# Re-timed software pipeline: the key/value pass and the order of stages in the query pass, on the tensor, scalar and vector engines

A Trainium2 kernel in raw Bass, reviewed for correctness before it was run.

## The reference

~~~python
import numpy as np
import jax
import jax.numpy as jnp
def _softmax(x, axis=-1):
    return jax.nn.softmax(x, axis=axis)
def _gelu(x):
    return jax.nn.gelu(x, approximate=True)
def _silu(x):
    return jax.nn.silu(x)
def _sigmoid(x):
    return jax.nn.sigmoid(x)
def _layernorm(x, axis=-1, eps=1e-05):
    m = jnp.mean(x, axis=axis, keepdims=True)
    v = jnp.var(x, axis=axis, keepdims=True)
    return (x - m) / jnp.sqrt(v + eps)
def _scatter_add(tgt, idx, src, axis=0):
    return tgt.at[idx].add(src)
def _segment_sum(src, seg, n):
    return jax.ops.segment_sum(src, seg, n)
kernel_name = 'mk_seq_postln_d1_jaxref_r8_e687d2'
def setup_inputs(seed: int=0):
    np.random.seed(seed)
    _w = jnp.asarray
    def _L0_attn_setup():
        import jax, jax.numpy as jnp
        import numpy as np
        DIM = 128
        HEADS = 16
        HEAD_DIM = DIM // HEADS
        FEAT = 32
        B, N = (4, 512)
        def _elu1(x):
            return jnp.where(x > 0, x + 1.0, jnp.exp(x))
        key = jax.random.key(seed)
        k_x, k_qkv, k_proj, k_wo, k_bo = jax.random.split(key, 5)
        x = jax.random.normal(k_x, (B, N, DIM), dtype=jnp.float32)
        w_qkv = jax.random.normal(k_qkv, (DIM, 3 * DIM), dtype=jnp.float32) * (1.0 / np.sqrt(DIM))
        proj_matrix = jax.random.normal(k_proj, (HEADS, HEAD_DIM, FEAT), dtype=jnp.float32) * (1.0 / np.sqrt(HEAD_DIM))
        w_out = jax.random.normal(k_wo, (DIM, DIM), dtype=jnp.float32) * (1.0 / np.sqrt(DIM))
        b_out = jax.random.normal(k_bo, (DIM,), dtype=jnp.float32) * 0.01
        return {'x': x, 'w_qkv': w_qkv, 'proj_matrix': proj_matrix, 'w_out': w_out, 'b_out': b_out}
    _L0_attn_in = _L0_attn_setup()
    def _L0_ffn_setup():
        import jax, jax.numpy as jnp
        import numpy as np
        B, S, H, F, E = (4, 256, 128, 512, 8)
        key = jax.random.key(seed)
        ks = jax.random.split(key, 8)
        s = 1.0 / np.sqrt(H)
        sf = 1.0 / np.sqrt(F)
        return {'x': jax.random.normal(ks[0], (B, S, H), jnp.float32), 'wr': jax.random.uniform(ks[1], (H, E), jnp.float32, -s, s), 'br': jax.random.uniform(ks[2], (E,), jnp.float32, -s, s), 'w1': jax.random.uniform(ks[3], (E, H, F), jnp.float32, -s, s), 'b1': jax.random.uniform(ks[4], (E, F), jnp.float32, -s, s), 'w2': jax.random.uniform(ks[5], (E, F, H), jnp.float32, -sf, sf), 'b2': jax.random.uniform(ks[6], (E, H), jnp.float32, -sf, sf)}
    _L0_ffn_in = _L0_ffn_setup()
    _d = {'L0_attn_x': _L0_attn_in['x'], 'L0_attn_w_qkv': _L0_attn_in['w_qkv'], 'L0_attn_proj_matrix': _L0_attn_in['proj_matrix'], 'L0_attn_w_out': _L0_attn_in['w_out'], 'L0_attn_b_out': _L0_attn_in['b_out'], 'L0_ffn_wr': _L0_ffn_in['wr'], 'L0_ffn_br': _L0_ffn_in['br'], 'L0_ffn_w1': _L0_ffn_in['w1'], 'L0_ffn_b1': _L0_ffn_in['b1'], 'L0_ffn_w2': _L0_ffn_in['w2'], 'L0_ffn_b2': _L0_ffn_in['b2']}
    _x0 = _d['L0_attn_x']
    _d['L0_attn_x'] = jax.random.normal(jax.random.fold_in(jax.random.key(seed), 1), (4, 1024, 128), dtype=_x0.dtype)
    del _x0
    return _d
def reference(L0_attn_x, L0_attn_w_qkv, L0_attn_proj_matrix, L0_attn_w_out, L0_attn_b_out, L0_ffn_wr, L0_ffn_br, L0_ffn_w1, L0_ffn_b1, L0_ffn_w2, L0_ffn_b2):
    def _L0_attn_ref(x, w_qkv, proj_matrix, w_out, b_out):
        import jax, jax.numpy as jnp
        import numpy as np
        DIM = 128
        HEADS = 16
        HEAD_DIM = DIM // HEADS
        FEAT = 32
        B, N = (4, 512)
        def _elu1(x):
            return jnp.where(x > 0, x + 1.0, jnp.exp(x))
        b, n, d = x.shape
        h, hd = (HEADS, HEAD_DIM)
        qkv = x @ w_qkv
        q, k, v = jnp.split(qkv, 3, axis=-1)
        to_heads = lambda t: t.reshape(b, n, h, hd).transpose(0, 2, 1, 3)
        q, k, v = (to_heads(q), to_heads(k), to_heads(v))
        q_proj = _elu1(jnp.einsum('bhnd,hdf->bhnf', q, proj_matrix))
        k_proj = _elu1(jnp.einsum('bhnd,hdf->bhnf', k, proj_matrix))
        kv = jnp.einsum('bhnf,bhnd->bhfd', k_proj, v)
        attn = jnp.einsum('bhnf,bhfd->bhnd', q_proj, kv)
        k_sum = k_proj.sum(axis=2)
        z = 1.0 / (jnp.einsum('bhnf,bhf->bhn', q_proj, k_sum) + 1e-08)
        attn = attn * z[..., None]
        out = attn.transpose(0, 2, 1, 3).reshape(b, n, d)
        return out @ w_out + b_out
    def _L0_ffn_ref(x, wr, br, w1, b1, w2, b2):
        import jax, jax.numpy as jnp
        import numpy as np
        B, S, H, F, E = (4, 256, 128, 512, 8)
        scores = jnp.einsum('bsh,he->bse', x, wr) + br
        expert_id = jnp.argmax(scores, axis=-1)
        h = jnp.einsum('bsh,ehf->ebsf', x, w1) + b1[:, None, None, :]
        h = jax.nn.gelu(h, approximate=False)
        y = jnp.einsum('ebsf,efh->ebsh', h, w2) + b2[:, None, None, :]
        one_hot = jax.nn.one_hot(expert_id, E, dtype=x.dtype)
        out = jnp.einsum('ebsh,bse->bsh', y, one_hot)
        return out
    x = L0_attn_x
    x = _layernorm(x + _L0_attn_ref(x, L0_attn_w_qkv, L0_attn_proj_matrix, L0_attn_w_out, L0_attn_b_out), axis=-1)
    x = _layernorm(x + _L0_ffn_ref(x, L0_ffn_wr, L0_ffn_br, L0_ffn_w1, L0_ffn_b1, L0_ffn_w2, L0_ffn_b2), axis=-1)
    return x
_drawn_inputs = setup_inputs
def setup_inputs(seed=0):
    import zlib
    import numpy as np
    out = dict(_drawn_inputs(seed))
    spreads = {}
    factors = {'L0_ffn_b1': 3.144}
    for name, (base, spread) in spreads.items():
        noise = np.random.default_rng([zlib.crc32(name.encode()), seed]).standard_normal(out[name].shape)
        drawn = base * np.exp(spread * noise) if base else spread * noise
        out[name] = jnp.asarray(drawn.astype(out[name].dtype))
    for name, factor in factors.items():
        out[name] = (out[name] * factor).astype(out[name].dtype)
    return out
~~~

## The kernel before

This version passed the check below.

Parts that the change does not touch are left out, as marked.

~~~python
from contextlib import ExitStack
import concourse.bass as bass
from concourse import mybir
F32 = mybir.dt.float32
F32R = mybir.dt.float32r
BF16 = mybir.dt.bfloat16
I32 = mybir.dt.int32
U32 = mybir.dt.uint32
ALU = mybir.AluOpType
ACT = mybir.ActivationFunctionType
AX = mybir.AxisListType
ENG = mybir.EngineType
P = 128
LN_EPS = 1e-5
DEN_EPS = 1e-8
def build(nc, x, w_qkv, proj, w_out, b_out, wr, br, w1, b1, w2, b2, out):
    B, N, D = x.shape
    H, HD, F = proj.shape
    E, _, FF = w1.shape
    T = B * N // P
    TB = N // P
    GT = 4
    G = T // GT
    NF = H * F
    C = NF // P
    HC = H // C
    CD = HC * HD
    FC = FF // P
    NT = T + E - 1
    CAP = B * N + P
    RW = D + 4
    NO_TOKEN = 1 << 20
    assert D == P and C * P == NF and GT * P == 512 and FF == 512 and E == 8
    x_rows = x.rearrange("b n d -> (b n) d")
    out_rows = out.rearrange("b n d -> (b n) d")
    x_groups = x_rows.rearrange("(g i p) d -> g p i d", i=GT, p=P)
    sorted_rows = nc.dram_tensor("sorted_rows", [E * CAP, RW], F32, kind="Internal").ap()
    ctx = ExitStack()
    with ctx:
        def sb(name, shape, dt=F32):
            return ctx.enter_context(nc.sbuf_tensor(name, shape, dt))
        def sem(name):
            return ctx.enter_context(nc.semaphore(name))
        pair = [ctx.enter_context(nc.psum_tensor(f"pair{i}", [P, 1024], F32)) for i in range(3)]
        bank = [pair[i // 2][:, (i % 2) * 512:(i % 2 + 1) * 512] for i in range(6)]
        bank += [ctx.enter_context(nc.psum_tensor(f"bank{i}", [P, 512], F32)) for i in range(6, 8)]
# ... lines 47 to 71 left out
        VB = 4
# ... lines 73 to 78 left out
        QB = 3
        XR = 4
# ... lines 81 to 120 left out
        XS = 12
        NY = 4
# ... lines 123 to 190 left out
        pick_ready = sem("pick_ready")
        next_ready = sem("next_ready")
        dest_ready = sem("dest_ready")
        scattered = [sem(f"scattered{i}") for i in range(XR)]
        tab_step = sem("tab_step")
        padded = sem("padded")
        xs_loaded = [sem(f"xs_loaded{i}") for i in range(XS)]
        xs_turned = sem("xs_turned")
        xsT_high = sem("xsT_high")
        xsT_low = sem("xsT_low")
        hid_pre = sem("hid_pre")
        hid_ready = sem("hid_ready")
        hid_turned = sem("hid_turned")
        hT_ready = sem("hT_ready")
        y_pre = sem("y_pre")
        yx_ready = sem("yx_ready")
        shift3_ready = sem("shift3_ready")
        res3_ready = sem("res3_ready")
        stats3_ready = sem("stats3_ready")
        mv3_ready = sem("mv3_ready")
        ve3_ready = sem("ve3_ready")
        rstd3_ready = sem("rstd3_ready")
        y_ready = sem("y_ready")
        stored = [sem(f"stored{i}") for i in range(NY)]
        TAB_STEPS = 15
        def reach(eng, s, count):
            if not isinstance(count, int) or count > 0:
                eng.wait_ge(s, count)
        def offset(eng, kind, table, t, most):
            return nc.values_load(table[0:1, t:t + 1], engines=(kind,), min_val=0, max_val=most,
                                  skip_runtime_bounds_check_because="made on the chip from counts that add up")
        def product(out, weights, moving, spans, stop=True):
            for w, m in ((0, 0), (0, 1), (1, 0)):
                for to, of in spans:
                    last = nc.tensor.matmul(out[:, to], weights[:, w, :], moving[:, m, of], start=(w + m == 0), stop=(w == 1))
            return last
        HALF = NF // 2
        kv_spans = [(slice(0, HALF), slice(0, HALF)), (slice(512, 512 + HALF + D), slice(HALF, NF + D))]
        keys = [pair[i][:, :].rearrange("p (a f) -> p a f", a=2)[:, :, 0:HALF] for i in range(3)]
        values = [pair[i][:, 512 + HALF:512 + HALF + D] for i in range(3)]
        kvT_part = [pair[i][:, HALF:512] for i in range(3)]
        kv_bank, xT_bank = bank[6], bank[7]
        def kvT_pair(b):
            return ((b + 1) * TB + 2) % 3 if b < B - 1 else 2
        kexp = qexp
        hid, hT = qfeat[:, 0, 0:2, :], qfeat[:, 0, 2:4, :]
        q_bank = [bank[0], bank[1], bank[2]]
        num_bank, den_bank = bank[3], bank[4]
        o_bank, t2_bank, s_bank = bank[5], bank[6], bank[7]
        BY_RELU = (0, 2)
        xs_bank = [bank[0], bank[1]]
        h_bank = [bank[2], bank[3]]
        hT_bank = [bank[4], bank[5]]
        y_bank = [bank[6], bank[7]]
        PASS2 = range(0, G + 3)
        block = ctx.enter_context(nc.Block())
        @block.sync
        def _(sp):
            sp.dma_start(wqkv_sb[:, :], w_qkv).then_inc(const_in, 16)
            sp.dma_start(proj_sb[:, :], proj.rearrange("h d f -> (h d) f")).then_inc(const_in, 16)
            sp.dma_start(xr[:, 0, :, :], x_groups[0]).then_inc(x_loaded[0], 16)
            sp.dma_start(xr[:, 1, :, :], x_groups[1]).then_inc(x_loaded[1], 16)
            sp.dma_start(wout_sb[:, :], w_out).then_inc(const_in, 16)
            sp.dma_start(bout_sb[:, :], b_out.rearrange("(a d) -> a d", a=1).to_broadcast([P, D])).then_inc(const_in, 16)
            sp.dma_start(wr_sb[:, :], wr).then_inc(const_in, 16)
            sp.dma_start(br_sb[:, :], br.rearrange("(a d) -> a d", a=1).to_broadcast([P, E])).then_inc(const_in, 16)
            w1_rows = w1.rearrange("e h f -> (e h) f")
            for i in range(2, max(G, E + 2)):
                if i < G:
                    sp.wait_ge(x_turned, (i - 1) * GT)
                    sp.dma_start(xr[:, i % 2, :, :], x_groups[i]).then_inc(x_loaded[i % 2], 16)
                if i - 2 < E:
                    e = i - 2
                    reach(sp, w1_ready, e - 1)
                    sp.dma_start(w1_raw[:, e % 2, :], w1_rows[e * P:(e + 1) * P, :]).then_inc(w1_loaded[e % 2], 16)
            sp.dma_start(w2_sb[:, :].rearrange("p (e c h) -> p e c h", e=E, c=FC),
                         w2.rearrange("e (c p) h -> p e c h", p=P)).then_inc(ffn_in, 16)
            b12 = b12_sb[:, :].rearrange("p (e f) -> p e f", e=E)
            sp.dma_start(b12[:, :, 0:FF], b1.unsqueeze(0).to_broadcast([P, E, FF])).then_inc(ffn_in, 16)
            sp.dma_start(b12[:, :, FF:FF + D], b2.unsqueeze(0).to_broadcast([P, E, D])).then_inc(ffn_in, 16)
            for g in range(G):
                reach(sp, res_ready, g - 1)
                sp.dma_start(xg[:, g % 2, :, :], x_groups[g]).then_inc(xg_loaded[g % 2], 16)
            sp.wait_ge(tab_step, TAB_STEPS)
            sp.wait_ge(pool_consts, 1)
            for e in range(E):
                at = sp.value_load(pad_at[0:1, e:e + 1], min_val=0, max_val=E * CAP - P)
# ... lines 278 to 383 left out
        def _(pe):
            mm = nc.tensor.matmul
            pe.wait_ge(pool_consts, 1)
            pe.wait_ge(const_in, 16 * 6)
            for i in range(2):
                nc.tensor.transpose(bank[0][:, i * P:(i + 1) * P], wqkv_sb[:, i * D:(i + 1) * D], ident[:, :]).then_inc(w_turned, 1)
            pe.wait_ge(w_turn_kept, 1)
            pe.wait_ge(proj_ready, 1)
            for i in (1, 0):
                mm(bank[1 + i][:, :], wT[:, i, :], proj_diag[:, :, :].rearrange("p h f -> p (h f)"),
                   start=True, stop=True).then_inc(w_feat_pre, 1)
            pe.wait_ge(w_high, 3)
            pe.wait_ge(w_low, 3)
            def turn(t):
                b = t // TB
                pe.wait_ge(x_loaded[(t // GT) % 2], 16 * (b + 1))
                reach(pe, xT_low, t)
                nc.tensor.transpose(xT_bank[:, 0:P], xr[:, (t // GT) % 2, t % GT, :], ident[:, :]).then_inc(x_turned, 1)
            def keys_values(t):
                pe.wait_ge(xT_high, t + 1)
                pe.wait_ge(xT_low, t + 1)
                reach(pe, k_done, t - 2)
                reach(pe, v_ready, t - 2)
                product(pair[t % 3], xT_all[:, :, t * P:(t + 1) * P], wkv_part, kv_spans).then_inc(kv_pre, 1)
            def add_kv(t):
                b = t // TB
                pe.wait_ge(k_done, t + 1)
                pe.wait_ge(v_ready, t + 1)
                if t % TB == 0:
                    reach(pe, kvT_kept, b)
                for a in range(2):
                    for k in range(C):
                        heads = slice(k * CD, (k + 1) * CD)
                        last = mm(kv_bank[heads, a * P:(a + 1) * P], ones_kv[:, :] if a else vals[:, t % VB, heads],
                                  kfeat[:, t % 2, k * P:(k + 1) * P],
                                  start=(t % TB == 0 and a == 0), stop=(t % TB == TB - 1), skip_group_check=True)
                last.then_inc(kv_added, 1)
            def turn_kv(b):
                pe.wait_ge(kvT_kept, b + 1)
                pe.wait_ge(k_done, min((b + 1) * TB, T))
                for a in range(2):
                    last = nc.tensor.transpose(kvT_part[kvT_pair(b)][:, a * P:(a + 1) * P], kvT[:, a * P:(a + 1) * P], ident[:, :])
                last.then_inc(kvT_turned, 1)
            for s in range(-3, T + 1):
                if s + 3 < T:
                    turn(s + 3)
                if s >= TB and s % TB == 0:
                    turn_kv(s // TB - 1)
                if 0 <= s + 2 < T:
                    keys_values(s + 2)
                if 0 <= s < T:
                    add_kv(s)
            def q_chunk(g, k):
                n = g * C + k
                reach(pe, q_done, n - QB + 1)
                product(q_bank[n % QB], wq_part[:, :, k * P:(k + 1) * P], xT_all[:, :, g * 512:(g + 1) * 512],
                        [(slice(0, 512), slice(0, 512))]).then_inc(q_pre, 1)
            def attend(g):
                b = g * GT // TB
                pe.wait_ge(q_done, C * (g + 1))
                pe.wait_ge(kv_kept, B)
                reach(pe, attnT_ready, g)
                for a in range(2):
                    for k in range(C):
                        heads = slice(k * CD, (k + 1) * CD)
                        at = (b * 2 + a) * D + k * CD
                        last = mm((den_bank, num_bank)[a == 0][heads, :], kv_diag[:, at:at + CD], qfeat[:, g % 2, k, :],
                                  start=True, stop=True, skip_group_check=True)
                last.then_inc(attn_pre, 1)
            def project(g):
                pe.wait_ge(attnT_ready, g + 1)
                reach(pe, res_ready, g)
                for i in range(GT):
                    last = mm(o_bank[:, i * P:(i + 1) * P], attnT[:, g % 2, i * P:(i + 1) * P], wout_sb[:, :],
                              start=True, stop=True)
                last.then_inc(out_pre, 1)
            def turn_x1(g):
                pe.wait_ge(x1_ready, g + 1)
                reach(pe, x1T_ready, g)
                for i in range(GT):
                    last = nc.tensor.transpose(t2_bank[:, i * P:(i + 1) * P], x1[:, g % XR, i, 0:D], ident[:, :])
                last.then_inc(x1_turned, 1)
            def scores(g):
                pe.wait_ge(x1T_ready, g + 1)
                reach(pe, next_ready, g)
                for i in range(GT):
                    last = mm(s_bank[:, i * E:(i + 1) * E], x1T[:, g % 2, i * P:(i + 1) * P], wr_sb[:, :],
                              start=True, stop=True)
                last.then_inc(score_pre, 1)
            def ranks(g):
                pe.wait_ge(onehot_ready, g + 1)
                slots = s_bank[:, 64:64 + (GT + 1) * E]
                mm(slots, before[:, :], onehot[:, :, :].rearrange("p i e -> p (i e)"), start=True, stop=False)
                for i in range(GT):
                    last = mm(s_bank[:, 64 + (i + 1) * E:64 + (GT + 1) * E], ones_bf[:, :],
                              onehot[:, i:i + 1, :].to_broadcast([P, GT - i, E]), start=False, stop=(i == GT - 1))
                last.then_inc(rank_pre, 1)
            for s in PASS2:
                if s < G:
                    q_chunk(s, 0)
                if 0 <= s - 3 < G:
                    turn_x1(s - 3)
                if s < G:
                    q_chunk(s, 1)
                if 0 <= s - 2 < G:
                    project(s - 2)
                if 0 <= s - 3 < G:
                    scores(s - 3)
                if s < G:
                    q_chunk(s, 2)
                if 0 <= s - 1 < G:
                    attend(s - 1)
                if s < G:
                    q_chunk(s, 3)
                if 0 <= s - 3 < G:
                    ranks(s - 3)
            pe.wait_ge(tab_step, TAB_STEPS)
            pe.wait_ge(ffn_in, 16 * 3)
            pe.wait_ge(w1_ready, E)
            pe.wait_ge(w1_high, E)
            w_at = {}
            def weights_of(t):
                w_at[t] = offset(pe, ENG.PE, w_tab, t, (E - 1) * FF)
            def turn(t):
                pe.wait_ge(xs_loaded[t % XS], 16 * (t // XS + 1))
                reach(pe, xsT_low, t - 1)
                nc.tensor.transpose(xs_bank[t % 2][:, 0:P], xs[:, t % XS, 0:D], ident[:, :]).then_inc(xs_turned, 1)
            def up(t):
                pe.wait_ge(xsT_high, t + 1)
                pe.wait_ge(xsT_low, t + 1)
                reach(pe, hid_ready, t - 1)
                product(h_bank[t % 2], xsT[:, t % 2, :, :], w1_part, [(slice(0, FF), bass.ds(w_at[t], FF))]).then_inc(hid_pre, 1)
            def turn_hidden(t):
                pe.wait_ge(hid_ready, t + 1)
                reach(pe, hT_ready, t - 1)
                for k in range(FC):
                    last = nc.tensor.transpose(hT_bank[t % 2][:, k * P:(k + 1) * P], hid[:, t % 2, k * P:(k + 1) * P], ident[:, :])
                last.then_inc(hid_turned, 1)
            def down(t):
                pe.wait_ge(hT_ready, t + 1)
                reach(pe, yx_ready, t - 1)
                for k in range(FC):
                    last = mm(y_bank[t % 2][:, 0:D], hT[:, t % 2, k * P:(k + 1) * P], w2_sb[:, bass.ds(w_at[t] + k * D, D)],
                              start=(k == 0), stop=(k == FC - 1))
                last.then_inc(y_pre, 1)
            for s in range(-2, NT + 1):
                if s + 2 < NT:
                    turn(s + 2)
                if 0 <= s + 1 < NT:
                    up(s + 1)
                if s + 2 < NT:
                    weights_of(s + 2)
                if 0 <= s < NT:
                    turn_hidden(s)
                if s >= 1:
                    down(s - 1)
        @block.scalar
        def _(act):
            a_ = nc.scalar
            a_.preload_act_table_set("natural_log_exp_and_others")
            act.wait_ge(w_turned, 2)
            a_.copy(wT[:, :, :].rearrange("p a b -> p (a b)"), bank[0][:, 0:2 * P]).then_inc(w_turn_kept, 1)
            a_.copy(wkv_part[:, 0, NF:NF + D], wqkv_sb[:, 2 * D:3 * D]).then_inc(w_high, 1)
            for i in (1, 0):
                act.wait_ge(w_feat_pre, 2 - i)
                a_.copy((wq_part, wkv_part)[i][:, 0, 0:NF], bank[1 + i][:, :]).then_inc(w_high, 1)
            act.wait_ge(pool_consts, 1)
            def keep_xT(t):
                act.wait_ge(x_turned, t + 1)
                a_.copy(xT_all[:, 0, t * P:(t + 1) * P], xT_bank[:, 0:P]).then_inc(xT_high, 1)
            def exp_keys(t):
                act.wait_ge(kv_pre, t + 1)
                reach(act, k_done, t - 2)
                e = kexp[:, t % 3, :].rearrange("p (a f) -> p a f", a=2)
                if t % 2:
                    a_.activation(e, keys[t % 3], ACT.Relu, bias=zero[:, :], scale=-1.0).then_inc(k_neg, 1)
                    act.wait_ge(k_neg, t // 2 + 1)
                    a_.activation(kexp[:, t % 3, :], kexp[:, t % 3, :], ACT.Exp, bias=zero[:, :], scale=-1.0).then_inc(k_exp, 1)
                else:
                    a_.activation(e, keys[t % 3], ACT.Exp).then_inc(k_exp, 1)
            def keep_values(t):
                reach(act, kv_added, t - VB + 1)
                a_.copy(vals[:, t % VB, :], values[t % 3]).then_inc(v_ready, 1)
            def keep_kvT(b):
                act.wait_ge(kv_added, (b + 1) * TB)
                reach(act, kvT_turned, b)
                a_.copy(kvT[:, :], kv_bank[:, 0:2 * P]).then_inc(kvT_kept, 1)
            for s in range(-3, T):
                if s + 3 < T:
                    keep_xT(s + 3)
                if s > 0 and s % TB == 0:
                    keep_kvT(s // TB - 1)
                if 0 <= s + 2 < T:
                    exp_keys(s + 2)
                    keep_values(s + 2)
            keep_kvT(B - 1)
            def exp_q(g, k):
                n = g * C + k
                act.wait_ge(q_pre, n + 1)
                reach(act, q_done, n - QB + 1)
                if k in BY_RELU:
                    a_.activation(qexp[:, n % QB, :], q_bank[n % QB][:, :], ACT.Relu, bias=zero[:, :], scale=-1.0).then_inc(q_neg, 1)
                    act.wait_ge(q_neg, g * len(BY_RELU) + BY_RELU.index(k) + 1)
                    a_.activation(qexp[:, n % QB, :], qexp[:, n % QB, :], ACT.Exp, bias=zero[:, :], scale=-1.0).then_inc(q_exp, 1)
                else:
                    a_.activation(qexp[:, n % QB, :], q_bank[n % QB][:, :], ACT.Exp).then_inc(q_exp, 1)
            def inverse(g):
                act.wait_ge(attn_pre, g + 1)
                reach(act, rden_ready, g - 1)
                a_.activation(den_inv[:, g % 2, :], den_bank[:, :], ACT.Ln, bias=den_eps[:, :]).then_inc(log_ready, 1)
                act.wait_ge(log_ready, g + 1)
                a_.activation(den_inv[:, g % 2, :], den_inv[:, g % 2, :], ACT.Exp, bias=zero[:, :], scale=-1.0).then_inc(inv_ready, 1)
            def layer_norm(g):
                par = g % 2
                act.wait_ge(shift_ready, g + 1)
                act.wait_ge(number_ready, g + 1)
                for i in range(GT):
                    last = a_.activation(x1[:, g % XR, i, 0:D], res[:, par, i, :], ACT.Identity,
                                         bias=shift[:, par, i:i + 1], scale=rstd[:, par, i:i + 1])
                last.then_inc(x1_ready, 1)
            def keep_x1T(g):
                act.wait_ge(x1_turned, g + 1)
                reach(act, score_pre, g - 1)
                a_.copy(x1T[:, g % 2, :], t2_bank[:, :]).then_inc(x1T_ready, 1)
            for s in PASS2:
                if s < G:
                    exp_q(s, 0)
                if 0 <= s - 3 < G:
                    keep_x1T(s - 3)
                if s < G:
                    exp_q(s, 1)
                    exp_q(s, 2)
                if 0 <= s - 1 < G:
                    inverse(s - 1)
                if s < G:
                    exp_q(s, 3)
                if 0 <= s - 2 < G:
                    layer_norm(s - 2)
            for s in range(-2, NT + 2):
                if s + 2 < NT:
                    t = s + 2
                    act.wait_ge(xs_turned, t + 1)
                    reach(act, hid_pre, t - 1)
                    a_.copy(xsT[:, t % 2, 0, :], xs_bank[t % 2][:, 0:P]).then_inc(xsT_high, 1)
                if 0 <= s < NT:
                    t = s
                    act.wait_ge(hid_turned, t + 1)
                    reach(act, y_pre, t - 1)
                    a_.activation(hT[:, t % 2, :], hT_bank[t % 2][:, :], ACT.Gelu).then_inc(hT_ready, 1)
                if s >= 2:
                    t = s - 2
                    act.wait_ge(shift3_ready, t + 1)
                    if t >= NY:
                        act.wait_ge(stored[t % NY], 16 * (t // NY))
                    a_.activation(y[:, t % NY, :], res3[:, t % 2, :], ACT.Identity, bias=shift3[:, t % 2, :],
                                  scale=rstd3[:, t % 2, :]).then_inc(y_ready, 1)
        @block.vector
        def _(dve):
            v = nc.vector
            dve.wait_ge(pool_consts, 1)
            dve.wait_ge(const_in, 16 * 6)
            v.tensor_tensor(proj_diag[:, :, :], proj_sb[:, :].unsqueeze(1).to_broadcast([P, H, F]),
                            head_mask[:, :].unsqueeze(2).to_broadcast([P, H, F]), ALU.mult).then_inc(proj_ready, 1)
            dve.wait_ge(w_high, 1)
            v.tensor_tensor(wkv_part[:, 1, NF:NF + D], wqkv_sb[:, 2 * D:3 * D], wkv_part[:, 0, NF:NF + D].bitcast(F32),
                            ALU.subtract).then_inc(w_low, 1)
            for i in (1, 0):
                dve.wait_ge(w_high, 3 - i)
                part = (wq_part, wkv_part)[i]
                v.tensor_tensor(part[:, 1, 0:NF], bank[1 + i][:, :], part[:, 0, 0:NF].bitcast(F32), ALU.subtract).then_inc(w_low, 1)
            def low_part(t):
                dve.wait_ge(xT_high, t + 1)
                v.tensor_tensor(xT_all[:, 1, t * P:(t + 1) * P], xT_bank[:, 0:P], xT_all[:, 0, t * P:(t + 1) * P].bitcast(F32),
                                ALU.subtract).then_inc(xT_low, 1)
            def features(t):
                e, f, k = [a.rearrange("p (a f) -> p a f", a=2) if a is not keys[t % 3] else a
                           for a in (kexp[:, t % 3, :], kfeat[:, t % 2, :], keys[t % 3])]
                dve.wait_ge(k_exp, t + 1)
                if t % 2 == 0:
                    v.tensor_scalar(kexp[:, t % 3, :], kexp[:, t % 3, :], 1.0, None, ALU.min).then_inc(k_min, 1)
                    dve.wait_ge(k_min, t // 2 + 1)
                if t > TB and t % TB == 2:
                    keep_kv(t // TB - 1)
                reach(dve, kv_added, t - 1)
                dve.wait_ge(v_ready, t + 1)
                if t % 2:
                    v.scalar_tensor_tensor(f, k, 0.0, e, ALU.max, ALU.add).then_inc(k_done, 1)
                else:
                    v.scalar_tensor_tensor(f, k, 1.0, e, ALU.add, ALU.max).then_inc(k_done, 1)
            def keep_kv(b):
                dve.wait_ge(kvT_turned, b + 1)
                v.tensor_tensor(kv_diag[:, b * 2 * D:(b + 1) * 2 * D], kvT_part[kvT_pair(b)], block_mask[:, :],
                                ALU.mult).then_inc(kv_kept, 1)
            for s in range(-3, T - 1):
                if s + 3 < T:
                    low_part(s + 3)
                if 0 <= s + 1 < T:
                    features(s + 1)
            keep_kv(B - 1)
            def q_features(g, k):
                n = g * C + k
                dve.wait_ge(q_exp, n + 1)
                reach(dve, attn_pre, g - 1)
                if k in BY_RELU:
                    v.scalar_tensor_tensor(qfeat[:, g % 2, k, :], q_bank[n % QB][:, :], 0.0, qexp[:, n % QB, :],
                                           ALU.max, ALU.add).then_inc(q_done, 1)
                else:
                    v.tensor_scalar(qexp[:, n % QB, :], qexp[:, n % QB, :], 1.0, None, ALU.min).then_inc(q_min, 1)
                    dve.wait_ge(q_min, g * (C - len(BY_RELU)) + k // 2 + 1)
                    v.scalar_tensor_tensor(qfeat[:, g % 2, k, :], q_bank[n % QB][:, :], 1.0, qexp[:, n % QB, :],
                                           ALU.add, ALU.max).then_inc(q_done, 1)
            def normalise_attn(g):
                dve.wait_ge(inv_ready, g + 1)
                v.scalar_tensor_tensor(newton[:, :], den_bank[:, :], DEN_EPS, den_inv[:, g % 2, :],
                                       ALU.add, ALU.mult).then_inc(newton_ready, 1)
                dve.wait_ge(newton_ready, g + 1)
                v.scalar_tensor_tensor(newton[:, :], newton[:, :], 2.0, den_inv[:, g % 2, :],
                                       ALU.subtract, ALU.mult).then_inc(rden_ready, 1)
                dve.wait_ge(rden_ready, g + 1)
                reach(dve, out_pre, g - 1)
                v.scalar_tensor_tensor(attnT[:, g % 2, :], num_bank[:, :], -1.0, newton[:, :],
                                       ALU.mult, ALU.mult).then_inc(attnT_ready, 1)
            def residual(g):
                par = g % 2
                dve.wait_ge(out_pre, g + 1)
                dve.wait_ge(xb_done, g + 1)
                reach(dve, x1_ready, g - 1)
                v.tensor_tensor(res[:, par, :, :], o_bank[:, :].rearrange("p (i d) -> p i d", i=GT), xg[:, par, :, :],
                                ALU.add).then_inc(res_ready, 1)
                dve.wait_ge(res_ready, g + 1)
                for i in range(GT):
                    last = v.bn_stats(stats[:, i, :], res[:, par, i, :])
                last.then_inc(stats_ready, 1)
                dve.wait_ge(stats_ready, g + 1)
                for i in range(GT):
                    last = v.bn_aggr(mean_var[:, par, i, :], stats[:, i, :])
                last.then_inc(mv_ready, 1)
                dve.wait_ge(mv_ready, g + 1)
                v.tensor_scalar(var_eps[:, par, :], mean_var[:, par, :, 1], LN_EPS, None, ALU.add).then_inc(ve_ready, 1)
            def shift_of(g):
                par = g % 2
                dve.wait_ge(rstd_ready, g + 1)
                reach(dve, x1_ready, g - 1)
                v.scalar_tensor_tensor(shift[:, par, :], mean_var[:, par, :, 0], -1.0, rstd[:, par, :],
                                       ALU.mult, ALU.mult).then_inc(shift_ready, 1)
            def route(g):
                dve.wait_ge(score_pre, g + 1)
                v.tensor_tensor(score[:, :, :], s_bank[:, 0:GT * E].rearrange("p (i e) -> p i e", e=E),
                                br_sb[:, :].unsqueeze(1).to_broadcast([P, GT, E]), ALU.add).then_inc(score_ready, 1)
                dve.wait_ge(score_ready, g + 1)
                for i in range(GT):
                    last = v.max(top[:, i, :], score[:, i, :])
                last.then_inc(top_ready, 1)
                dve.wait_ge(top_ready, g + 1)
                for i in range(GT):
                    last = v.max_index(top_at[:, i, :], top[:, i, :], score[:, i, :])
                last.then_inc(top_at_ready, 1)
                dve.wait_ge(top_at_ready, g + 1)
                v.tensor_tensor(onehot[:, 0:GT, :], expert_no[:, :].unsqueeze(1).to_broadcast([P, GT, E]),
                                top_at[:, :, 0:1].to_broadcast([P, GT, E]), ALU.is_equal).then_inc(onehot_ready, 1)
            def rows(g):
                ring = g % XR
                dve.wait_ge(rank_pre, g + 1)
                if g:
                    dve.wait_ge(next_ready, g)
                slots = s_bank[:, 64:64 + (GT + 1) * E].rearrange("p (i e) -> p i e", e=E)
                v.tensor_tensor(row_of[:, :, :], slots[:, 0:GT, :], next_row[:, :].unsqueeze(1).to_broadcast([P, GT, E]),
                                ALU.add).then_inc(row_ready, 1)
                dve.wait_ge(row_ready, g + 1)
                v.tensor_tensor(next_row[:, :], slots[:, GT, :], next_row[:, :], ALU.add).then_inc(next_ready, 1)
                v.tensor_tensor(row_pick[:, :, :], row_of[:, :, :], onehot[:, 0:GT, :], ALU.mult).then_inc(pick_ready, 1)
                dve.wait_ge(pick_ready, g + 1)
                if g >= XR:
                    dve.wait_ge(scattered[ring], 16 * GT * (g // XR))
                with nc.allow_low_precision(reason="row numbers are exact integers"):
                    v.tensor_reduce(dest[:, ring, :], row_pick[:, :, :], AX.X, ALU.add).then_inc(dest_ready, 1)
            for s in PASS2:
                if 0 <= s - 2 < G:
                    normalise_attn(s - 2)
                if s < G:
                    q_features(s, 0)
                    q_features(s, 1)
                if 0 <= s - 2 < G:
                    residual(s - 2)
                if 0 <= s - 3 < G:
                    route(s - 3)
                if s < G:
                    q_features(s, 2)
                if 0 <= s - 2 < G:
                    shift_of(s - 2)
                if 0 <= s - 3 < G:
                    rows(s - 3)
                if s < G:
                    q_features(s, 3)
            done = [0]
            def then(ins):
                done[0] += 1
                ins.then_inc(tab_step, 1)
                dve.wait_ge(tab_step, done[0])
            dve.wait_ge(next_ready, G)
            then(v.tensor_copy(pad_at[:, :], next_row[0:1, :]))
            then(v.tensor_tensor(used[:, :], next_row[0:1, :], region[0:1, :], ALU.subtract))
            then(v.tensor_scalar(used_i[:, :], used[:, :], float(P - 1), None, ALU.add))
            then(v.tensor_scalar(tiles_i[:, :], used_i[:, :], P.bit_length() - 1, None, ALU.arith_shift_right))
            then(v.tensor_copy(tiles_f[:, :], tiles_i[:, :]))
            then(v.tensor_tensor_scan(tiles_end[:, :], ones_e[:, :], tiles_f[:, :], 0.0, ALU.mult, ALU.add))
            then(v.tensor_scalar(jump[:, :], tiles_f[:, :], -float(P), float(CAP), ALU.mult, ALU.add))
            then(v.tensor_tensor(past[:, :, :], tile_no[:, :].unsqueeze(2).to_broadcast([1, NT, E - 1]),
                                 tiles_end[:, 0:E - 1].unsqueeze(1).to_broadcast([1, NT, E - 1]), ALU.is_ge))
            then(v.tensor_reduce(t_expert[:, :], past[:, :, :], AX.X, ALU.add))
            then(v.tensor_tensor(past_jump[:, :, :], past[:, :, :],
                                 jump[:, 0:E - 1].unsqueeze(1).to_broadcast([1, NT, E - 1]), ALU.mult))
            then(v.tensor_reduce(t_jump[:, :], past_jump[:, :, :], AX.X, ALU.add))
            then(v.scalar_tensor_tensor(t_row[:, :], tile_no[:, :], float(P), t_jump[:, :], ALU.mult, ALU.add))
            then(v.tensor_scalar(row_tab[:, :], t_row[:, :], next_row[0:1, E - 1:E], None, ALU.min))
            then(v.tensor_scalar(w_tab[:, :], t_expert[:, :], float(FF), None, ALU.mult))
            then(v.tensor_scalar(b_tab[:, :], t_expert[:, :], float(FF + D), None, ALU.mult))
            assert done[0] == TAB_STEPS
            dve.wait_ge(ffn_in, 16 * 3)
            b_at = {0: offset(dve, ENG.DVE, b_tab, 0, (E - 1) * (FF + D))}
            for s in range(-2, NT + 2):
                if s + 2 < NT:
                    t = s + 2
                    dve.wait_ge(xsT_high, t + 1)
                    reach(dve, hid_pre, t - 1)
                    v.tensor_tensor(xsT[:, t % 2, 1, :], xs_bank[t % 2][:, 0:P], xsT[:, t % 2, 0, :].bitcast(F32),
                                    ALU.subtract).then_inc(xsT_low, 1)
                if 0 <= s + 1 < NT:
                    t = s + 1
                    dve.wait_ge(hid_pre, t + 1)
                    reach(dve, hid_turned, t - 1)
                    v.tensor_tensor(hid[:, t % 2, :], h_bank[t % 2][:, :], b12_sb[:, bass.ds(b_at[t], FF)], ALU.add).then_inc(hid_ready, 1)
                if 0 < s + 2 < NT:
                    b_at[s + 2] = offset(dve, ENG.DVE, b_tab, s + 2, (E - 1) * (FF + D))
                if 0 <= s - 2 < NT:
# ... lines 819 to 835 left out
_INS = ['L0_attn_x', 'L0_attn_w_qkv', 'L0_attn_proj_matrix', 'L0_attn_w_out', 'L0_attn_b_out', 'L0_ffn_wr',
        'L0_ffn_br', 'L0_ffn_w1', 'L0_ffn_b1', 'L0_ffn_w2', 'L0_ffn_b2']
_OUTS = [((4, 1024, 128), 'float32')]
def kernel(**inputs):
# ... lines 840 to 845 left out
    for name in _INS:
        a = _np.ascontiguousarray(inputs[name])
        arrays[f"in_{name}_dram"] = a
        args.append(nc.dram_tensor(f"in_{name}_dram", a.shape, _mybir.dt.from_np(a.dtype), kind="ExternalInput").ap())
    for i, (shape, dtype) in enumerate(_OUTS):
        dt = _mybir.dt.from_np(_np.dtype(dtype))
        args.append(nc.dram_tensor(f"out_{i}_dram", shape, dt, kind="ExternalOutput").ap())
    build(nc, *args)
    r = _run(nc, [arrays], core_ids=[0])
    got = tuple(r.results[0][f"out_{i}_dram"] for i in range(len(_OUTS)))
    return got[0]
~~~

## The change

The change gives each engine more slack between dependent stages. In the first pass the scalar engine's exponentials, the vector engine's features and the tensor engine's key/value accumulation each run one trip later. The per-batch transpose of the accumulated product moves with them and borrows the spare columns of the next PSUM pair in rotation. In the second pass the query chunks, routing, projection and ranking are reordered so that an engine has independent work while it waits.

~~~diff
--- before.py
+++ after.py
@@ -230,9 +230,9 @@
         values = [pair[i][:, 512 + HALF:512 + HALF + D] for i in range(3)]
         kvT_part = [pair[i][:, HALF:512] for i in range(3)]
         kv_bank, xT_bank = bank[6], bank[7]
         def kvT_pair(b):
-            return ((b + 1) * TB + 2) % 3 if b < B - 1 else 2
+            return ((b + 1) * TB + 3) % 3 if b < B - 1 else 2
         kexp = qexp
         hid, hT = qfeat[:, 0, 0:2, :], qfeat[:, 0, 2:4, :]
         q_bank = [bank[0], bank[1], bank[2]]
         num_bank, den_bank = bank[3], bank[4]
@@ -423,17 +423,17 @@
                 pe.wait_ge(k_done, min((b + 1) * TB, T))
                 for a in range(2):
                     last = nc.tensor.transpose(kvT_part[kvT_pair(b)][:, a * P:(a + 1) * P], kvT[:, a * P:(a + 1) * P], ident[:, :])
                 last.then_inc(kvT_turned, 1)
-            for s in range(-3, T + 1):
+            for s in range(-3, T + 2):
                 if s + 3 < T:
                     turn(s + 3)
-                if s >= TB and s % TB == 0:
+                if s > TB and s % TB == 1:
                     turn_kv(s // TB - 1)
                 if 0 <= s + 2 < T:
                     keys_values(s + 2)
-                if 0 <= s < T:
-                    add_kv(s)
+                if 0 <= s - 1 < T:
+                    add_kv(s - 1)
             def q_chunk(g, k):
                 n = g * C + k
                 reach(pe, q_done, n - QB + 1)
                 product(q_bank[n % QB], wq_part[:, :, k * P:(k + 1) * P], xT_all[:, :, g * 512:(g + 1) * 512],
@@ -480,24 +480,23 @@
                 last.then_inc(rank_pre, 1)
             for s in PASS2:
                 if s < G:
                     q_chunk(s, 0)
+                    q_chunk(s, 1)
                 if 0 <= s - 3 < G:
                     turn_x1(s - 3)
                 if s < G:
-                    q_chunk(s, 1)
+                    q_chunk(s, 2)
+                if 0 <= s - 3 < G:
+                    scores(s - 3)
                 if 0 <= s - 2 < G:
                     project(s - 2)
-                if 0 <= s - 3 < G:
-                    scores(s - 3)
-                if s < G:
-                    q_chunk(s, 2)
                 if 0 <= s - 1 < G:
                     attend(s - 1)
-                if s < G:
-                    q_chunk(s, 3)
                 if 0 <= s - 3 < G:
                     ranks(s - 3)
+                if s < G:
+                    q_chunk(s, 3)
             pe.wait_ge(tab_step, TAB_STEPS)
             pe.wait_ge(ffn_in, 16 * 3)
             pe.wait_ge(w1_ready, E)
             pe.wait_ge(w1_high, E)
@@ -567,17 +566,16 @@
             def keep_kvT(b):
                 act.wait_ge(kv_added, (b + 1) * TB)
                 reach(act, kvT_turned, b)
                 a_.copy(kvT[:, :], kv_bank[:, 0:2 * P]).then_inc(kvT_kept, 1)
-            for s in range(-3, T):
+            for s in range(-3, T + 2):
                 if s + 3 < T:
                     keep_xT(s + 3)
-                if s > 0 and s % TB == 0:
+                if s > TB and s % TB == 1:
                     keep_kvT(s // TB - 1)
-                if 0 <= s + 2 < T:
-                    exp_keys(s + 2)
-                    keep_values(s + 2)
-            keep_kvT(B - 1)
+                if 0 <= s + 1 < T:
+                    exp_keys(s + 1)
+                    keep_values(s + 1)
             def exp_q(g, k):
                 n = g * C + k
                 act.wait_ge(q_pre, n + 1)
                 reach(act, q_done, n - QB + 1)
@@ -607,12 +605,12 @@
                 a_.copy(x1T[:, g % 2, :], t2_bank[:, :]).then_inc(x1T_ready, 1)
             for s in PASS2:
                 if s < G:
                     exp_q(s, 0)
+                    exp_q(s, 1)
                 if 0 <= s - 3 < G:
                     keep_x1T(s - 3)
                 if s < G:
-                    exp_q(s, 1)
                     exp_q(s, 2)
                 if 0 <= s - 1 < G:
                     inverse(s - 1)
                 if s < G:
@@ -661,9 +659,9 @@
                 dve.wait_ge(k_exp, t + 1)
                 if t % 2 == 0:
                     v.tensor_scalar(kexp[:, t % 3, :], kexp[:, t % 3, :], 1.0, None, ALU.min).then_inc(k_min, 1)
                     dve.wait_ge(k_min, t // 2 + 1)
-                if t > TB and t % TB == 2:
+                if t > TB and t % TB == 3:
                     keep_kv(t // TB - 1)
                 reach(dve, kv_added, t - 1)
                 dve.wait_ge(v_ready, t + 1)
                 if t % 2:
@@ -673,13 +671,13 @@
             def keep_kv(b):
                 dve.wait_ge(kvT_turned, b + 1)
                 v.tensor_tensor(kv_diag[:, b * 2 * D:(b + 1) * 2 * D], kvT_part[kvT_pair(b)], block_mask[:, :],
                                 ALU.mult).then_inc(kv_kept, 1)
-            for s in range(-3, T - 1):
+            for s in range(-3, T):
                 if s + 3 < T:
                     low_part(s + 3)
-                if 0 <= s + 1 < T:
-                    features(s + 1)
+                if s >= 0:
+                    features(s)
             keep_kv(B - 1)
             def q_features(g, k):
                 n = g * C + k
                 dve.wait_ge(q_exp, n + 1)
@@ -762,18 +760,18 @@
                     normalise_attn(s - 2)
                 if s < G:
                     q_features(s, 0)
                     q_features(s, 1)
+                if 0 <= s - 3 < G:
+                    route(s - 3)
                 if 0 <= s - 2 < G:
                     residual(s - 2)
+                if s < G:
+                    q_features(s, 2)
                 if 0 <= s - 3 < G:
-                    route(s - 3)
-                if s < G:
-                    q_features(s, 2)
+                    rows(s - 3)
                 if 0 <= s - 2 < G:
                     shift_of(s - 2)
-                if 0 <= s - 3 < G:
-                    rows(s - 3)
                 if s < G:
                     q_features(s, 3)
             done = [0]
             def then(ins):
~~~

## The check

The check is the build for the chip, then a run in the instruction-level simulator with its race detector on. The run must end, and the outputs must be finite and agree with the reference within bounds. The ways it can end:

A. it passes
B. a data race: two accesses to the same memory (SBUF, PSUM or DRAM) that nothing orders, a PSUM bank conflict among them
C. a semaphore race: a wait that different increments can meet, or an increment or clear that is not ordered with a wait and can change what the wait sees
D. deadlock or hang: instructions wait on each other for ever, whether the build finds the cycle, the simulator stops, or the run times out
E. NaN or inf turns up in an output or on the way
F. wrong values: finite, but they differ from the reference by more than the check allows
G. a read of memory that was never written or still holds another tile's data, or an access out of bounds
H. the build refuses the kernel: no space, an operand or instruction that the hardware rules do not allow, or a check of the builder such as low-precision accumulation
I. the chip stops the program with an error

## The review, before the run

Sizes: T=32, TB=8, B=4, G=8, QB=3, VB=4. `pair[i]` is banks 2i and 2i+1. `keys[i]` takes columns 0:256 of both banks. `kvT_part[i]` takes columns 256:512 of bank 2i, so it shares a bank with half of the keys.

**Borrowed PSUM half, the riskiest place.**
- `turn_kv(0)` now runs at s=9, just before `keys_values(11)`. `kvT_pair(0)` is 11%3=2, so the transposes write bank 4.
- The previous user of pair 2 is t=8. Its last reader is the `scalar_tensor_tensor` of `features(8)` on the vector engine, which signals `k_done`=9.
- `turn_kv` still waits only for `k_done >= min((b + 1) * TB, T)`, which is 8 and covers t=0..7. The old schedule borrowed pair 10%3=1, last used by t=7, so 8 was enough there.

Other paths that could order `features(8)` before the transposes:
- `turn(12)` waits `xT_low >= 12`. That is `low_part(11)`, which the vector engine issues at s=8 before `features(8)`.
- `kvT_kept >= 1` comes from `keep_kvT(0)`. It follows `keep_xT(12)` (which needs `turn(12)`), `exp_keys(9)` (`k_done >= 7`) and `kv_added >= 8`. `add_kv(7)` in turn needs only `k_done >= 8`.
- `keys_values(11)` does wait for `k_done >= 9`, but it is issued after `turn_kv(0)`.

None of these reaches `features(8)`. A tensor-engine write and a vector-engine read of bank 4, on the same partitions, are unordered.

The columns are disjoint, so the values would survive a byte-level view. The Trainium skill's PSUM page says two engines in one bank and quadrant collide even at different columns.

The pattern repeats for b=1 (s=17, pair 1, t=16) and b=2 (s=25, pair 0, t=24). For b=3 the wait is 32, which covers every trip.

The scalar engine is the slower one here, so the vector read probably finishes first in practice. That is timing, not an ordering.

**Rest of the borrowed half.** `keep_kv(0)` runs in `features(11)` after `k_exp >= 12`, so `keys_values(11)` and the scalar read are finished. `keys_values(14)` waits for `k_done >= 12`, which follows the read. The start flag of `keys_values(11)` clears bits, not the transposed data. Safe.

**First-pass rings.**
- `kfeat`: `features(t)` waits `kv_added >= t-1`. Safe.
- `vals`: `keep_values(t)` waits `kv_added >= t-3`. Safe with four slots.
- `kexp`: `k_done >= t-2` covers three slots.
- `keys_values(t)` waits for `k_done` and `v_ready` at t-2, covering its own rotation.

**Trip counts.** `keep_kvT` and `turn_kv` run at s=9, 17, 25 and 33, four times each. `add_kv` covers 0..31, `exp_keys` 0..31 and `features` 0..31. `kv_kept` reaches 4.

**Deadlock, first pass.** `features(s)` needs `exp_keys(s)` from scalar trip s-1 and `add_kv(s-2)` from tensor trip s-1. `add_kv(s-1)` needs `features(s-1)`. No cycle.

**Second pass.**
- `scores` precedes `project`, and `route` precedes `residual`. `ranks` follows `attend`, and `rows` follows `features` chunk 2. Every wait is met by an earlier or independent step.
- `q_chunk(s,2)` needs `q_done >= 4s`, from the previous trip. `q_chunk(s,3)` needs only chunk 0 of this trip.
- `s_bank`: `ranks` waits `onehot_ready`; `scores` waits `next_ready`. Both are bank-wide orders.
- `rows` before `shift_of` adds no dependence on `rstd_ready`.

**Handover.** `q_bank` reuse follows `add_kv(31)`, which waits `k_done >= 32`. `den_bank` (bank 4) is first written by `attend(0)` after `kv_kept >= 4`.

**Numerics and shapes.** The arithmetic, dtypes and slices are unchanged.

Least trusted: the `k_done` wait in `turn_kv` against the new `kvT_pair`.

Chances: A 0.15, B 0.78, C 0.01, D 0.03, E 0.003, F 0.012, G 0.005, H 0.005, I 0.005.

Forecast: B

## The result

The version failed with a data race.

~~~text
PsumBankConflict: PSUM bank conflict (core 0): PE WRITE(pair2) and the earlier DVE READ(pair2) both use PSUM bank 4, partitions 0-31, and nothing orders them: the earlier instruction is DVE instruction #30 and engine PE is only synchronized with DVE instructions through #28. Two engines may not access one 2048-byte PSUM bank within the same 32-partition quadrant at the same time, reads included and whether or not their bytes overlap (here partitions 0-127 on DVE and 0-127 on PE): the bank is one single-ported RAM per partition and the hardware does not arbitrate. On trn2 the NEFF runs to completion and NRT reports TRAINIUM_NC_ERROR_TYPE_PSUM_COLLISION (NRT_EXEC_COMPLETED_WITH_ERR, code 1004), a colliding read can return corrupted data and a colliding Activation or DVE write is mostly dropped; measured for every pairing of a PE write, an Activation read or write and a DVE read or write in one block, clean across quadrants and across banks. Order the two with a semaphore wait, or put them on different banks. (neuron-cc's scheduler fences such pairs, in a pass concourse does not run; Tile serializes the accesses to each PSUM bank.)
Prior Instruction I-5208 : DVE TensorScalarPtr wait:S[v_ready]>=9 out=[dt.float32@kfeat_set:[[1024, 128], [1, 512]]] in=[dt.float32@pair2_set:[[1024, 128], [512, 2], [1, 256]], 1, dt.float32@qexp_set+1024:[[1536, 128], [1, 512]]] op0=AluOpType.add reverse0=False op1=AluOpType.max reverse1=False apply_transpose=False is_tensor_scalar_addr=False is_scalar_tensor_tensor=True is_tensor_tensor_scan=False negate_second_output=False  update:S[k_done]++1
Current Instruction I-1256 :  PE Matmult wait:S[k_done]>=8 out=[dt.float32@pair2_set+256:[[1024, 128], [1, 128]]] in=[dt.float32@ident_set:[[128, 128], [1, 128]], dt.float32@kvT_set:[[256, 128], [1, 128]]] start_tensor_calc=True stop_tensor_calc=True is_transpose=True tile_size=(128, 128) tile_position=(0, 0) 
~~~

## The repair

A later version passed the same check. Against the failing version:

~~~diff
--- before.py
+++ after.py
@@ -414,19 +414,19 @@
                 for a in range(2):
                     for k in range(C):
                         heads = slice(k * CD, (k + 1) * CD)
                         last = mm(kv_bank[heads, a * P:(a + 1) * P], ones_kv[:, :] if a else vals[:, t % VB, heads],
                                   kfeat[:, t % 2, k * P:(k + 1) * P],
                                   start=(t % TB == 0 and a == 0), stop=(t % TB == TB - 1), skip_group_check=True)
                 last.then_inc(kv_added, 1)
             def turn_kv(b):
                 pe.wait_ge(kvT_kept, b + 1)
-                pe.wait_ge(k_done, min((b + 1) * TB, T))
+                pe.wait_ge(k_done, min((b + 1) * TB + 1, T))
                 for a in range(2):
                     last = nc.tensor.transpose(kvT_part[kvT_pair(b)][:, a * P:(a + 1) * P], kvT[:, a * P:(a + 1) * P], ident[:, :])
                 last.then_inc(kvT_turned, 1)
             for s in range(-3, T + 2):
                 if s + 3 < T:
                     turn(s + 3)
                 if s > TB and s % TB == 1:
                     turn_kv(s // TB - 1)
                 if 0 <= s + 2 < T:
~~~

## Why

**The fault.** Two edits moved the borrowed PSUM half while the wait that guards it stayed put. `kvT_pair` went from `((b + 1) * TB + 2) % 3` to `((b + 1) * TB + 3) % 3`. On the tensor engine `turn_kv` moved from `s % TB == 0` to `s % TB == 1`. The guard inside `turn_kv` remained `pe.wait_ge(k_done, min((b + 1) * TB, T))`.

With TB=8, the old version called `turn_kv(0)` at s=8 and used pair 10%3=1. The latest tile that had used pair 1 was t=7. `features(7)` makes `k_done` 8, so a wait for 8 was exact.

The failing version calls `turn_kv(0)` at s=9 and uses pair 11%3=2. The latest user of pair 2 is t=8. Its `features(8)` reads `keys[2]`, which lies partly in bank 4, and only its completion makes `k_done` 9. A wait for 8 stops one tile short.

**Matching the message.** The earlier instruction waits for `v_ready` at 9, uses add then max, and reads `pair2_set`. That is the even-tile form in `features(8)`. The later one is a transpose that waits for `k_done>=8` and writes `pair2_set+256`, the first half of `kvT_part[2]`.

The instruction numbers agree when the vector engine's instructions are counted from 1:
- four set-up instructions, then `low_part(0)` to `low_part(2)`, make #7;
- an even trip adds three (low part, min, features) and an odd trip adds two, so trips 0 to 7 end at #27;
- trip 8 issues `low_part(11)` as #28, the min as #29 and the features read as #30.

The tensor engine knows the vector engine through #28 because `turn(12)` at s=9 waits for `xT_low` at 12, which is `low_part(11)`. Nothing before `turn_kv(0)` reaches #30. `keys_values(11)` does wait for `k_done` at 9, but it follows `turn_kv(0)` in the same trip.

The bytes are disjoint: in bank 4 the read takes columns 0:256 and the two transposes write 256:512. The conflict is over the bank.

By the same arithmetic b=1 (pair 1, t=16) and b=2 (pair 0, t=24) have the same gap. No message about them is shown. For b=3 the wait was already 32, which covers every tile.

**The repair.** The one changed line is `pe.wait_ge(k_done, min((b + 1) * TB + 1, T))`. It asks for 9, 17, 25 and 32. `k_done` is raised by the very vector instruction that reads the bank, so the wait orders the last reader of the borrowed pair before the transposes. It is a cure, not a way to quiet the checker. It also covers the scalar engine's reads for t=8, since `features(8)` waits for `k_exp` and `v_ready` at 9.

The new wait closes no cycle. `features(8)` needs `add_kv(6)` and `keys_values(8)`, which the tensor engine issues at s=7 and s=6, before `turn_kv(0)`. `low_part(11)`, ahead of it on the vector engine, needs `turn(11)`, issued at s=8.

The rest of the change stayed as it was, and that version passed. The later `add_kv`, the shifted scalar and vector loops and the reordered second pass therefore needed no correction under this check.

**Not settled.** No run shows whether the two accesses would overlap in time, or whether the values of the failing version would have been right.

## On a chip

It can do harm: by the Trainium skill's PSUM page, two engines in one bank and quadrant at the same moment raise `PSUM_COLLISION` even on disjoint columns, the run ends with status 1004, and a colliding read mostly gets wrong data. The tool message gives the same code and says that a colliding read can return corrupted data. It happens only if the vector read and the transpose really overlap, which nothing shown measures.

## The review in hindsight

The review named the fault and chose the right letter. The deciding step set the new pair against the old count: "The previous user of pair 2 is t=8", while `turn_kv` "still waits only for `k_done >= min((b + 1) * TB, T)`, which is 8". It then followed other routes that might have led to `features(8)`. The route it traced through `turn(12)` and `low_part(11)` ends exactly where the tool's #28 does. It also treated the bank, not the bytes, as the thing in conflict.

One sentence is unsupported: "The scalar engine is the slower one here, so the vector read probably finishes first in practice." No run or code line shows either half. The review rightly did not rest the forecast on it.

## What to carry to other kernels

When a change moves a stage to a later trip or rotates which buffer it borrows, recompute the last user of that buffer and compare it with the number in the guarding wait. A count that was exact for the old slot can be one short for the new one. In PSUM do this per bank and quadrant: disjoint columns do not separate two engines. A later wait in the same trip does not protect an instruction issued before it.
